# Shared-expert gate projection, its tanh and gating product moved earlier in the software-pipelined token loop, with reordered softmax exponentials and one new semaphore

A Trainium2 kernel in raw Bass, reviewed for correctness before it was run.

## The reference

~~~python
import numpy as np
import jax
import jax.numpy as jnp
def _softmax(x, axis=-1):
    return jax.nn.softmax(x, axis=axis)
def _gelu(x):
    return jax.nn.gelu(x, approximate=True)
def _silu(x):
    return jax.nn.silu(x)
def _sigmoid(x):
    return jax.nn.sigmoid(x)
def _layernorm(x, axis=-1, eps=1e-05):
    m = jnp.mean(x, axis=axis, keepdims=True)
    v = jnp.var(x, axis=axis, keepdims=True)
    return (x - m) / jnp.sqrt(v + eps)
def _scatter_add(tgt, idx, src, axis=0):
    return tgt.at[idx].add(src)
def _segment_sum(src, seg, n):
    return jax.ops.segment_sum(src, seg, n)
kernel_name = 'mk_seq_preln_d1_jaxref_r8_daf3a8'
def setup_inputs(seed: int=0):
    np.random.seed(seed)
    _w = jnp.asarray
    def _L0_attn_setup():
        import jax, jax.numpy as jnp
        import numpy as np
        D_MODEL = 256
        N_HEADS = 16
        HEAD_DIM = D_MODEL // N_HEADS
        WINDOW = 32
        G = 16
        LN_EPS = 1e-05
        def _sparse_mask(T, dtype=jnp.float32):
            i = jnp.arange(T)[:, None]
            j = jnp.arange(T)[None, :]
            band = (j <= i) & (j >= i - WINDOW + 1)
            neg = jnp.array(-jnp.inf, dtype)
            mask = jnp.full((G + T, G + T), neg, dtype)
            mask = mask.at[:G, :].set(0.0)
            mask = mask.at[:, :G].set(0.0)
            mask = mask.at[G:, G:].set(jnp.where(band, jnp.array(0.0, dtype), neg))
            return mask
        key = jax.random.key(seed)
        ks = jax.random.split(key, 6)
        B, T, D = (2, 256, D_MODEL)
        s = 1.0 / np.sqrt(D)
        return {'x': jax.random.normal(ks[0], (B, T, D), jnp.float32), 'global_tokens': jax.random.normal(ks[1], (1, G, D), jnp.float32) * 0.02, 'ln_scale': jnp.ones((D,), jnp.float32), 'ln_bias': jnp.zeros((D,), jnp.float32), 'Wq': jax.random.normal(ks[2], (D, D), jnp.float32) * s, 'Wk': jax.random.normal(ks[3], (D, D), jnp.float32) * s, 'Wv': jax.random.normal(ks[4], (D, D), jnp.float32) * s, 'Wo': jax.random.normal(ks[5], (D, D), jnp.float32) * s}
    _L0_attn_in = _L0_attn_setup()
    def _L0_ffn_setup():
        import jax, jax.numpy as jnp
        import numpy as np
        TOP_K = 6
        CAP_FACTOR = 2
        def _shared_swiglu(x, wg, wu, wd):
            return jax.nn.silu(x @ wg.T) * (x @ wu.T) @ wd.T
        key = jax.random.key(seed)
        ks = jax.random.split(key, 8)
        B, S, D, E, F, FS = (4, 256, 256, 64, 176, 352)
        scale = jnp.float32(0.02)
        return {'hidden_states': jax.random.normal(ks[0], (B, S, D), jnp.float32), 'gate_w': jax.random.normal(ks[1], (E, D), jnp.float32) * scale, 'w_gate': jax.random.normal(ks[2], (E, F, D), jnp.float32) * scale, 'w_up': jax.random.normal(ks[3], (E, F, D), jnp.float32) * scale, 'w_down': jax.random.normal(ks[4], (E, D, F), jnp.float32) * scale, 'sh_gate': jax.random.normal(ks[5], (FS, D), jnp.float32) * scale, 'sh_up': jax.random.normal(ks[6], (FS, D), jnp.float32) * scale, 'sh_down': jax.random.normal(ks[7], (D, FS), jnp.float32) * scale}
    _L0_ffn_in = _L0_ffn_setup()
    _d = {'L0_attn_x': _L0_attn_in['x'], 'L0_attn_global_tokens': _L0_attn_in['global_tokens'], 'L0_attn_ln_scale': _L0_attn_in['ln_scale'], 'L0_attn_ln_bias': _L0_attn_in['ln_bias'], 'L0_attn_Wq': _L0_attn_in['Wq'], 'L0_attn_Wk': _L0_attn_in['Wk'], 'L0_attn_Wv': _L0_attn_in['Wv'], 'L0_attn_Wo': _L0_attn_in['Wo'], 'L0_ffn_gate_w': _L0_ffn_in['gate_w'], 'L0_ffn_w_gate': _L0_ffn_in['w_gate'], 'L0_ffn_w_up': _L0_ffn_in['w_up'], 'L0_ffn_w_down': _L0_ffn_in['w_down'], 'L0_ffn_sh_gate': _L0_ffn_in['sh_gate'], 'L0_ffn_sh_up': _L0_ffn_in['sh_up'], 'L0_ffn_sh_down': _L0_ffn_in['sh_down']}
    _x0 = _d['L0_attn_x']
    _d['L0_attn_x'] = jax.random.normal(jax.random.fold_in(jax.random.key(seed), 1), (1, 2048, 256), dtype=_x0.dtype)
    del _x0
    return _d
def reference(L0_attn_x, L0_attn_global_tokens, L0_attn_ln_scale, L0_attn_ln_bias, L0_attn_Wq, L0_attn_Wk, L0_attn_Wv, L0_attn_Wo, L0_ffn_gate_w, L0_ffn_w_gate, L0_ffn_w_up, L0_ffn_w_down, L0_ffn_sh_gate, L0_ffn_sh_up, L0_ffn_sh_down):
    def _L0_attn_ref(x, global_tokens, ln_scale, ln_bias, Wq, Wk, Wv, Wo):
        import jax, jax.numpy as jnp
        import numpy as np
        D_MODEL = 256
        N_HEADS = 16
        HEAD_DIM = D_MODEL // N_HEADS
        WINDOW = 32
        G = 16
        LN_EPS = 1e-05
        def _sparse_mask(T, dtype=jnp.float32):
            i = jnp.arange(T)[:, None]
            j = jnp.arange(T)[None, :]
            band = (j <= i) & (j >= i - WINDOW + 1)
            neg = jnp.array(-jnp.inf, dtype)
            mask = jnp.full((G + T, G + T), neg, dtype)
            mask = mask.at[:G, :].set(0.0)
            mask = mask.at[:, :G].set(0.0)
            mask = mask.at[G:, G:].set(jnp.where(band, jnp.array(0.0, dtype), neg))
            return mask
        B, T, D = x.shape
        residual = x
        mu = jnp.mean(x, axis=-1, keepdims=True)
        var = jnp.mean(jnp.square(x - mu), axis=-1, keepdims=True)
        xn = (x - mu) * jax.lax.rsqrt(var + LN_EPS) * ln_scale + ln_bias
        g = jnp.broadcast_to(global_tokens, (B, G, D))
        xg = jnp.concatenate([g, xn], axis=1)
        def proj(W):
            return (xg @ W.T).reshape(B, G + T, N_HEADS, HEAD_DIM)
        Q, K, V = (proj(Wq), proj(Wk), proj(Wv))
        scale = HEAD_DIM ** (-0.5)
        scores = jnp.einsum('bqhd,bkhd->bhqk', Q, K) * scale
        scores = scores + _sparse_mask(T, scores.dtype)[None, None]
        attn = jax.nn.softmax(scores, axis=-1)
        out = jnp.einsum('bhqk,bkhd->bqhd', attn, V).reshape(B, G + T, D)
        out = out[:, G:] @ Wo.T
        return out + residual
    def _L0_ffn_ref(hidden_states, gate_w, w_gate, w_up, w_down, sh_gate, sh_up, sh_down):
        import jax, jax.numpy as jnp
        import numpy as np
        TOP_K = 6
        CAP_FACTOR = 2
        def _shared_swiglu(x, wg, wu, wd):
            return jax.nn.silu(x @ wg.T) * (x @ wu.T) @ wd.T
        B, S, D = hidden_states.shape
        E = gate_w.shape[0]
        x = hidden_states.reshape(-1, D)
        N = x.shape[0]
        A = N * TOP_K
        C = CAP_FACTOR * ((A + E - 1) // E)
        scores = jax.nn.softmax(x @ gate_w.T, axis=-1)
        topk_w, topk_idx = jax.lax.top_k(scores, TOP_K)
        topk_w = topk_w / (topk_w.sum(-1, keepdims=True) + 1e-20)
        flat_e = topk_idx.reshape(-1)
        flat_w = topk_w.reshape(-1)
        order = jnp.argsort(flat_e)
        se = flat_e[order]
        st = order // TOP_K
        sw = flat_w[order]
        counts = jnp.bincount(flat_e, length=E)
        offsets = jnp.cumsum(counts) - counts
        pos = jnp.arange(A) - offsets[se]
        valid = pos < C
        pos_c = jnp.minimum(pos, C - 1)
        buf = jnp.zeros((E, C, D), x.dtype).at[se, pos_c].add(jnp.where(valid[:, None], x[st], jnp.zeros((), x.dtype)))
        g = jnp.einsum('ecd,efd->ecf', buf, w_gate)
        u = jnp.einsum('ecd,efd->ecf', buf, w_up)
        eo = jnp.einsum('ecf,edf->ecd', jax.nn.silu(g) * u, w_down)
        gathered = eo[se, pos_c] * (sw * valid.astype(sw.dtype))[:, None]
        y = jnp.zeros_like(x).at[st].add(gathered).reshape(B, S, D)
        return y + _shared_swiglu(hidden_states, sh_gate, sh_up, sh_down)
    x = L0_attn_x
    x = x + _L0_attn_ref(_layernorm(x, axis=-1), L0_attn_global_tokens, L0_attn_ln_scale, L0_attn_ln_bias, L0_attn_Wq, L0_attn_Wk, L0_attn_Wv, L0_attn_Wo)
    x = x + _L0_ffn_ref(_layernorm(x, axis=-1), L0_ffn_gate_w, L0_ffn_w_gate, L0_ffn_w_up, L0_ffn_w_down, L0_ffn_sh_gate, L0_ffn_sh_up, L0_ffn_sh_down)
    return x
_drawn_inputs = setup_inputs
def setup_inputs(seed=0):
    import zlib
    import numpy as np
    out = dict(_drawn_inputs(seed))
    spreads = {'L0_attn_ln_scale': (1.0, 0.2), 'L0_attn_ln_bias': (0.0, 0.1)}
    factors = {'L0_attn_global_tokens': 26.376,
     'L0_ffn_gate_w': 8.0,
     'L0_ffn_w_gate': 8.0,
     'L0_ffn_w_up': 8.0,
     'L0_ffn_w_down': 8.0,
     'L0_ffn_sh_gate': 5.791,
     'L0_ffn_sh_up': 5.729,
     'L0_ffn_sh_down': 5.73}
    for name, (base, spread) in spreads.items():
        noise = np.random.default_rng([zlib.crc32(name.encode()), seed]).standard_normal(out[name].shape)
        drawn = base * np.exp(spread * noise) if base else spread * noise
        out[name] = jnp.asarray(drawn.astype(out[name].dtype))
    for name, factor in factors.items():
        out[name] = (out[name] * factor).astype(out[name].dtype)
    return out
~~~

## The kernel before

This version deadlocked:

~~~text
DeadlockException: Deadlock detected!
simulate(): machine quiescent with 31 timeline(s) still parked — deadlock:
  core 0 I-129: parked on SemWait { wait: SyncWait { sync_type: semaphore, id: 128, ant_name: Some("v_evac"), wait_mode: sem_ge_imm, wait_value: Some(7), wait_reg: None }, receive_overhead_ns: 0 }
  core 0 I-3599: parked on SemWait { wait: SyncWait { sync_type: semaphore, id: 167, ant_name: Some("g_done"), wait_mode: sem_ge_imm, wait_value: Some(1), wait_reg: None }, receive_overhead_ns: 8 }
  core 0 I-3601: parked on DeviceAcquire { device: Engine { engine: Activation, component: WAIT_STAGE }, role: OTHER, parts: DeviceParts { mask: 65535, mode: 0 } }
  core 0 I-4999: parked on SemWait { wait: SyncWait { sync_type: semaphore, id: 169, ant_name: Some("tanh_ready"), wait_mode: sem_ge_imm, wait_value: Some(1), wait_reg: None }, receive_overhead_ns: 7 }
  core 0 I-5001: parked on DeviceAcquire { device: Engine { engine: DVE, component: WAIT_STAGE }, role: OTHER, parts: DeviceParts { mask: 65535, mode: 0 } }
  core 0 I-6607: parked on SemWait { wait: SyncWait { sync_type: semaphore, id: 143, ant_name: Some("var_ready"), wait_mode: sem_ge_imm, wait_value: Some(4), wait_reg: None }, receive_overhead_ns: 8 }
  core 0 I-931: parked on DeviceAcquire { device: Engine { engine: PE, component: WAIT_STAGE }, role: OTHER, parts: DeviceParts { mask: 65535, mode: 0 } }
[cut]
~~~

Parts that the change does not touch are left out, as marked.

~~~python
from contextlib import ExitStack
import concourse.bass as bass
from concourse import mybir
F32 = mybir.dt.float32
BF16 = mybir.dt.bfloat16
I32 = mybir.dt.int32
U32 = mybir.dt.uint32
ALU = mybir.AluOpType
ACT = mybir.ActivationFunctionType
AX = mybir.AxisListType
P = 128
T, D = 2048, 256
NT = T // P
DC = D // P
H, HD, G, WIN = 16, 16, 16, 32
BLK = 64
NB = P // BLK
WK = WIN + BLK
NK = WK + G
RG = 4
NJ = H // RG
HV = HD + 1
EX, TOPK, F, FS = 64, 6, 176, 352
CAP = 2 * ((T * TOPK + EX - 1) // EX)
MAIN = 256
TPE = CAP // P
FT = F - P
W1C = 2 * P + 64 + FT
META = D
ROW = 272
ZW = 2176
ZN = EX * CAP * ROW // (P * ZW)
LN_EPS = 1e-5
SM_SCALE = float(HD) ** -0.5
NEG = -1e30
BIG = 1 << 15
UN = 4
SG = 512
FC = 3
FSP = FC * P
# ... lines 41 to 61 left out
def build(nc, x, glob, ln_s, ln_b, wq, wk, wv, wo, gate, w1, w2, shg, shu, shd, out):
    rows = nc.dram_tensor("expert_rows", (EX * CAP, ROW), F32, kind="Internal").ap()
    acc_a = nc.dram_tensor("acc_a", (T + CAP, D), F32, kind="Internal").ap()
    acc_b = nc.dram_tensor("acc_b", (T + CAP, D), F32, kind="Internal").ap()
    with ExitStack() as ctx:
        def sb(name, shape, dt=F32):
            return ctx.enter_context(nc.sbuf_tensor(name, shape, dt))
        def sem(name):
            return ctx.enter_context(nc.semaphore(name))
        def sem2(name, n=2):
            return [sem(f"{name}{j}") for j in range(n)]
        PS = ctx.enter_context(nc.psum_tensor("PS", [P, 8, 512], F32))
# ... lines 74 to 89 left out
        gate_s = sb("gate_s", [P, DC, EX])
        shg_s = sb("shg_s", [P, DC, FSP])
        shu_s = sb("shu_s", [P, DC, FSP])
        shd_s = sb("shd_s", [P, 3, D])
        XA = sb("XA", [P, NT, D])
        XN = sb("XN", [P, 2, D])
# ... lines 96 to 111 left out
        QT = sb("QT", [P, 2, DC, NB, 2, BLK])
        KW = sb("KW", [P, 2, DC, NB, NK])
        VS = sb("VS", [P, 2, H, HV])
        VW = sb("VW", [P, UN, NB, H, HV])
        SM = sb("SM", [P, 2, H, NK])
        smax = sb("smax", [P, 2, H])
        PT = sb("PT", [P, RG, NJ, P])
        rden = sb("rden", [P, H])
        AO = sb("AO", [P, 2, D])
        AOT = sb("AOT", [P, 2, DC, P])
        X1 = sb("X1", [P, NT, D])
        XR = sb("XR", [P, UN, ROW])
        X2T = sb("X2T", [P, 2, DC, P])
        gmax = sb("gmax", [P, 1])
        gexp = sb("gexp", [P, EX])
# ... lines 127 to 136 left out
        M = sb("M", [P, 2, EX], BF16)
# ... lines 138 to 144 left out
        TH = sb("TH", [P, FC, P])
        SG1 = sb("SG1", [P, FC, P])
        SH = sb("SH", [P, FC, P])
        W1 = sb("W1", [P, UN, DC, W1C])
        W2 = sb("W2", [P, UN, 2, D])
        XG = sb("XG", [P, UN, 2, ROW])
        XET = sb("XET", [P, 2, DC, MAIN])
# ... lines 152 to 155 left out
        SL = sb("SL", [P, 2, 2, MAIN])
        HE = sb("HE", [P, 2, 2, MAIN])
        YE = sb("YE", [P, UN, 2, D])
# ... lines 159 to 165 left out
        x_loaded = sem2("x_loaded", 4)
        dve_0 = sem("dve_0")
        dve_l, pool_l = sem("dve_l"), sem("pool_l")
        norm_ready = sem("norm_ready")
        stat1, stat2 = sem("stat1"), sem("stat2")
        xa_ready, xn_ready, res_ready = sem("xa_ready"), sem("xn_ready"), sem("res_ready")
        tr_done, xt_evac, aot_evac = sem("tr_done"), sem("xt_evac"), sem("aot_evac")
        qk_done, qk_evac = sem("qk_done"), sem("qk_evac")
        vo_done, v_evac, x1_ready = sem("vo_done"), sem("v_evac"), sem("x1_ready")
        vw_loaded = sem2("vw_loaded", UN)
        s_done, s_read = sem("s_done"), sem("s_read")
        max_ready, exp_ready = sem("max_ready"), sem("exp_ready")
        pt_done, pt_evac, pv_done = sem("pt_done"), sem("pt_evac"), sem("pv_done")
        ao_ready, x2_ready = sem("ao_ready"), sem("x2_ready")
        var_ready, rstd_ready = sem("var_ready"), sem("rstd_ready")
        x2t_done, x2t_evac = sem("x2t_done"), sem("x2t_evac")
        gp_done = sem("gp_done")
        gmax_ready, gexp_ready, topi_ready = sem("gmax_ready"), sem("gexp_ready"), sem("topi_ready")
        choice_ready, hot_ready, wts_ready = sem("choice_ready"), sem("hot_ready"), sem("wts_ready")
        m_ready, macc_ready = sem("m_ready"), sem("macc_ready")
        pos_read, pos_ready = sem("pos_read"), sem("pos_ready")
        token_ready = sem("token_ready")
        slot_ready, slot_stored = sem("slot_ready"), sem2("slot_stored", UN)
        cnt_done, cmax_ready = sem("cnt_done"), sem("cmax_ready")
        routed = sem("routed")
        g_done, u_done, tanh_ready = sem("g_done"), sem("u_done"), sem("tanh_ready")
        sh_mul, shd_done, sh_add = sem("sh_mul"), sem("shd_done"), sem("sh_add")
        a_ready, b_ready = sem("a_ready"), sem("b_ready")
        ew_loaded = sem2("ew_loaded", UN)
        idx_ready = sem("idx_ready")
        xg_loaded = sem2("xg_loaded", UN)
        dve_e = sem("dve_e")
        et_done, et_evac = sem("et_done"), sem("et_evac")
        gu_done, gt_done = sem("gu_done"), sem("gt_done")
        silu_ready, h_ready = sem("silu_ready"), sem("h_ready")
        dn_done, y_ready = sem("dn_done"), sem("y_ready")
        y_stored = sem2("y_stored", UN)
        out_stored, out_summed = sem("out_stored"), sem("out_summed")
        cst = sem("cst")
        S_ps = PS[:, 0:4, 0:NJ * NK].rearrange("p g (j k) -> p g j k", j=NJ)
        SM_v = SM[:, :, :, :].rearrange("p t (g j) k -> p t g j k", g=RG)
        PT_ps = PS[0:NK, 0:4, :].rearrange("p g (j q) -> p g j q", j=NJ)
        AOT_ps = PS[:, 4, 0:D].rearrange("p (c q) -> p c q", c=DC)
        XT_ps = PS[:, 4, D:2 * D].rearrange("p (c q) -> p c q", c=DC)
        O_ps = PS[:, 4, 0:H * HV].rearrange("p (h v) -> p h v", h=H)
        X2T_ps = PS[:, 5, 0:D].rearrange("p (c q) -> p c q", c=DC)
        gate_ps = PS[:, 5, D:D + EX]
        pos_ps = PS[:, 5, D + EX:D + 2 * EX]
        cnt_ps = PS[:, 5, D + 2 * EX:D + 3 * EX]
        down_ps = PS[:, 6, 0:D]
        V_ps = PS[:, 6, 0:D]
        WO_ps = PS[:, 6, D:2 * D]
        u_ps = PS[:, 6, 0:FSP].rearrange("p (f t) -> p f t", f=FC)
        Q_ps = PS[:, 7, 0:D].rearrange("p (c q) -> p c q", c=DC)
        K_ps = PS[:, 7, D:2 * D].rearrange("p (c q) -> p c q", c=DC)
        g_ps = PS[:, 7, 0:FSP].rearrange("p (f t) -> p f t", f=FC)
        LB, LP, LC, LD, LE, LF = 1, 2, 3, 4, 5, 6
        def steps(step):
# ... lines 224 to 239 left out
        TAIL = (4, 7)
        NW = 8
        NE = 3
# ... lines 243 to 245 left out
        def _(sp):
# ... lines 247 to 253 left out
            for dst, src in ((wq_s, wq), (wk_s, wk), (wv_s, wv), (gT, glob), (wo_s, wo), (gate_s, gate)):
                sp.dma_start(dst[:, :, :], src.rearrange(chunk, p=P)).then_inc(w_loaded, 16)
            sp.dma_start(shg_s[:, :, 0:FS], shg.rearrange(chunk, p=P)).then_inc(sh_loaded, 16)
            def weights(e, j):
                sp.dma_start(W1[:, j], w1[bass.ds(e, 1)].rearrange("e p c n -> p (e c) n")).then_inc(ew_loaded[j], 16)
# ... lines 259 to 326 left out
        def _(pe):
# ... lines 328 to 338 left out
            def step(s):
                a, b1, b2, c, d1, d2, e1, e2 = (s - k for k in (0, LB, LP, LC, LD, LE, LE, LF))
                if live(b1):
                    pe.wait_ge(qk_evac, b1 + 1)
                    if b1 > 0:
                        pe.wait_ge(s_read, RG * b1)
                    if b1 > 1:
                        pe.wait_ge(pt_evac, RG * (b1 - 1))
                    for half in range(2):
                        for k in range(DC):
                            for w in range(NB):
                                for g in (2 * half, 2 * half + 1):
                                    r = slice(32 * g, 32 * g + 32)
                                    mm = pe.matmul(S_ps[:, g, NB * k + w, :],
                                                   QT[r, b1 % 2, k, w].rearrange("p e q -> p (e q)"),
                                                   KW[r, b1 % 2, k, w, :], start=True, stop=True)
                        mm.then_inc(s_done, 1)
                if live(d1):
                    pe.wait_ge(x2_ready, d1 + 1)
                    if d1 > 0:
                        pe.wait_ge(gexp_ready, d1)
                        pe.wait_ge(topi_ready, d1)
                    if d1 > 1:
                        pe.wait_ge(pos_read, d1 - 1)
                    for k in range(DC):
                        mm = pe.transpose(X2T_ps[:, k, :], XR[:, d1 % UN, k * P:(k + 1) * P], ident[:, :])
                    mm.then_inc(x2t_done, 1)
                if live(e2):
                    pe.wait_ge(sh_mul, e2 + 1)
                    for f in range(FC):
                        mm = pe.matmul(down_ps, SH[:, f, :], shd_s[:, f, :], start=(f == 0), stop=(f == FC - 1))
                    mm.then_inc(shd_done, 1)
                if live(c):
                    pe.wait_ge(ao_ready, c + 1)
                    for k in range(DC):
                        mm = pe.transpose(AOT_ps[:, k, :], AO[:, c % 2, k * P:(k + 1) * P], ident[:, :])
                if live(a):
                    pe.wait_ge(xn_ready, a + 1)
                    if a == 0:
                        pe.wait_ge(glob_evac, 1)
                    else:
                        pe.wait_ge(xt_evac, a)
                    for k in range(DC):
                        mm = pe.transpose(XT_ps[:, k, :], XN[:, a % 2, k * P:(k + 1) * P], ident[:, :])
                if live(a) or live(c):
                    mm.then_inc(tr_done, 1)
                def transposes(n):
                    pe.wait_ge(exp_ready, RG * b2 + n + 1)
                    if live(b1):
                        pe.wait_ge(s_read, RG * b1 + n + 1)
                    if b2 > 0:
                        pe.wait_ge(pt_evac, RG * (b2 - 1) + n + 1)
                    for k in range(NJ):
                        mm = pe.transpose(PT_ps[:, n, k, :], SM[:, b2 % 2, NJ * n + k, :], ident[:, :])
                    mm.then_inc(pt_done, 1)
                if live(b2):
                    transposes(0)
                    transposes(1)
                if live(a) or live(c):
                    if a > 0:
                        pe.wait_ge(v_evac, min(a, NT))
                    if c > 0:
                        pe.wait_ge(x1_ready, c)
# ... lines 402 to 410 left out
                        mm = pe.matmul(WO_ps, AOT[:, c % 2, k, :], wo_s[:, k, :], start=(k == 0), stop=(k == DC - 1))
                if live(a) or live(c):
                    mm.then_inc(vo_done, 1)
                if live(d1):
                    pe.wait_ge(x2t_evac, d1 + 1)
                    for k in range(DC):
                        mm = pe.matmul(gate_ps, X2T[:, d1 % 2, k, :], gate_s[:, k, :], start=(k == 0), stop=(k == DC - 1))
                if live(d2):
                    pe.wait_ge(m_ready, d2 + 1)
                    if d2 > 0:
                        pe.wait_ge(macc_ready, d2)
                    if not live(d1):
                        pe.wait_ge(gexp_ready, NT)
                        pe.wait_ge(topi_ready, NT)
                        pe.wait_ge(pos_read, d2)
                    pe.matmul(pos_ps, tri[:, :], M[:, d2 % 2, :], start=True, stop=False)
                    mm = pe.matmul(pos_ps, ones[:, :], Macc[:, :], start=False, stop=True)
                if live(d1) or live(d2):
                    mm.then_inc(gp_done, 1)
                if live(b2):
                    transposes(2)
                    transposes(3)
                if live(a):
                    if a > 0:
                        pe.wait_ge(qk_evac, a)
                    for ps, w in ((Q_ps, wq_s), (K_ps, wk_s)):
                        for k in range(DC):
                            for m in range(DC):
                                mm = pe.matmul(ps[:, k, :], w[:, m, k * P:(k + 1) * P], xnT[:, a % 2, m, :],
                                               start=(m == 0), stop=(m == DC - 1))
                    mm.then_inc(qk_done, 1)
                if live(e1):
                    pe.wait_ge(qk_evac, min(a + 1, NT))
                    for f in range(FC):
                        for k in range(DC):
                            mm = pe.matmul(g_ps[:, f, :], shg_s[:, k, f * P:(f + 1) * P], X2T[:, e1 % 2, k, :],
                                           start=(k == 0), stop=(k == DC - 1))
                    mm.then_inc(g_done, 1)
                    pe.wait_ge(v_evac, min(a + 1, NT))
                    pe.wait_ge(x1_ready, min(c + 1, NT))
                    if live(e2):
                        pe.wait_ge(sh_add, e2 + 1)
                    for f in range(FC):
                        for k in range(DC):
                            mm = pe.matmul(u_ps[:, f, :], shu_s[:, k, f * P:(f + 1) * P], X2T[:, e1 % 2, k, :],
                                           start=(k == 0), stop=(k == DC - 1))
                    mm.then_inc(u_done, 1)
                if live(b2):
                    pe.wait_ge(xt_evac, min(a + 1, NT))
                    if live(c):
                        pe.wait_ge(aot_evac, c + 1)
                    pe.wait_ge(vw_loaded[b2 % UN], vw_all(b2))
                    for n in range(RG):
                        pe.wait_ge(pt_evac, RG * b2 + n + 1)
                        for k in range(DC):
                            for e in range(2):
                                h = 8 * k + 2 * n + e
                                for q in range(NB):
                                    mm = pe.matmul(O_ps[q * BLK:(q + 1) * BLK, h, :],
                                                   PT[0:NK, n, NB * k + q, e * BLK:(e + 1) * BLK],
                                                   VW[0:NK, b2 % UN, q, h, :], start=True, stop=True)
                        mm.then_inc(pv_done, 1)
            pe.wait_ge(sh_loaded, 16 * 4)
# ... lines 474 to 534 left out
        def _(act):
# ... lines 536 to 553 left out
            a.then_inc(glob_evac, 1)
            def normalise(a):
                if a >= 2:
                    act.wait_ge(tr_done, a - 1)
                act.activation(XN[:, a % 2, :], XA[:, a, :], ACT.Identity,
                               bias=nmean2[:, a:a + 1], scale=rstd2[:, a:a + 1]).then_inc(xn_ready, 1)
            def exps(b, g):
                act.wait_ge(max_ready, 2 * b + g // 2 + 1)
                for k in range(NJ):
                    h = NJ * g + k
                    i = act.activation(SM[:, b % 2, h], SM[:, b % 2, h], ACT.Exp, bias=smax[:, b % 2, h:h + 1])
                i.then_inc(exp_ready, 1)
            def pt_copies(b, first):
                for n in (first, first + 1):
                    act.wait_ge(pt_done, RG * b + n + 1)
                    if b > 0:
                        act.wait_ge(pv_done, RG * (b - 1) + n + 1)
                    act.copy(PT[0:NK, n], PT_ps[:, n]).then_inc(pt_evac, 1)
            def step(s):
                a, b1, b2, c, d1, d2, e1 = (s - k for k in (0, LB, LP, LC, LD, LE, LE))
                if live(d1):
                    act.wait_ge(x2t_done, d1 + 1)
                    if d1 >= 2:
                        act.wait_ge(u_done, d1 - 1)
                    act.copy(X2T[:, d1 % 2], X2T_ps).then_inc(x2t_evac, 1)
                if live(c):
                    act.wait_ge(tr_done, c + LC + 1)
                    if c >= 2:
                        act.wait_ge(vo_done, c + LC - 1)
                    act.copy(AOT[:, c % 2], AOT_ps).then_inc(aot_evac, 1)
                if live(a):
                    act.wait_ge(tr_done, a + 1)
                    if a >= 2:
                        act.wait_ge(vo_done, a - 1)
                        act.wait_ge(qk_done, a - 1)
                    for k in range(DC):
                        i = act.activation(xnT[:, a % 2, k, :], XT_ps[:, k, :], ACT.Identity,
                                           bias=lns[:, 1, k:k + 1], scale=lns[:, 0, k:k + 1])
                    i.then_inc(xt_evac, 1)
                if live(b2):
                    pt_copies(b2, 0)
                if live(a):
                    act.wait_ge(vo_done, a + 1)
                    if a >= 2:
                        act.wait_ge(vw_loaded[(a - 1) % UN], vw_all(a - 1))
                    if live(c):
                        act.wait_ge(x1_ready, c + 1)
                    act.copy(VS[:, a % 2, :, 0:HD], V_ps.rearrange("p (h v) -> p h v", h=H)).then_inc(v_evac, 1)
                if live(b1):
                    exps(b1, 0)
                if live(b2):
                    pt_copies(b2, 2)
                if live(b1):
                    exps(b1, 1)
                if live(d1):
                    act.wait_ge(gmax_ready, d1 + 1)
                    act.wait_ge(topi_ready, d1 + 1)
                    if live(d2):
                        act.wait_ge(pos_read, d2 + 1)
                    if d1 > 0:
                        act.wait_ge(wts_ready, d1)
                    act.activation(etop[:, :], top[:, 0:TOPK], ACT.Exp, bias=gmax[:, 0:1], accum_out=esum[:, 0:1])
                    act.activation(gexp[:, :], gate_ps, ACT.Exp, bias=gmax[:, 0:1],
                                   accum_out=gsum[:, 0:1]).then_inc(gexp_ready, 1)
                if live(e1):
                    act.wait_ge(g_done, e1 + 1)
                    if e1 > 0:
                        act.wait_ge(sh_mul, e1)
                    act.activation(TH[:, :, :], g_ps, ACT.Tanh, scale=0.5).then_inc(tanh_ready, 1)
                if live(a):
                    act.wait_ge(qk_done, a + 1)
                    if a >= 2:
                        act.wait_ge(s_done, 2 * (a - 1))
                    for e in range(2):
                        act.mul(QT[:, a % 2, :, :, e, :], Q_ps.rearrange("p c (k q) -> p c k q", k=NB), parity[:, e:e + 1])
                    if a == 0:
                        act.copy(KW[:, 0, :, 0, 0:WIN], KW[:, 1, :, 1, WK - WIN:WK])
                    else:
                        act.wait_ge(qk_evac, a)
                        act.copy(KW[:, a % 2, :, 0, 0:WIN], KW[:, 1 - a % 2, :, 1, WK - WIN:WK])
                    act.copy(KW[:, a % 2, :, 0, WIN:WK], K_ps[:, :, 0:BLK])
                    act.copy(KW[:, a % 2, :, 1, 0:WK], K_ps[:, :, BLK - WIN:P]).then_inc(qk_evac, 1)
                if live(b1):
                    exps(b1, 2)
                    exps(b1, 3)
                if live(a + 1):
                    normalise(a + 1)
            act.wait_ge(norm_ready, 1)
            normalise(0)
            steps(step)
            act.wait_ge(cmax_ready, 1)
            most = act.value_load(cmax[0:1, 0:1], min_val=0, max_val=T)
            def experts(base, nt):
                n = nt * P
                def silus(e):
                    q = e.odd
                    act.wait_ge(gu_done, e.times(1, base + 1))
                    if base or not e.first(2):
                        act.wait_ge(h_ready, e.times(2, 2 * base - 2))
                    act.activation(SL[:, q, 0, 0:n], PS[:, 2 + q, 0:n], ACT.Silu).then_inc(silu_ready, 1)
                    act.wait_ge(gt_done, e.times(1, base + 1))
                    act.activation(SL[0:FT, q, 1, 0:n], PS[0:FT, TAIL[q], 0:n], ACT.Silu).then_inc(silu_ready, 1)
                def weighted(e):
                    act.wait_ge(dn_done, e.times(1, base + 1))
                    act.wait_ge(idx_ready, e.times(1, base + 1))
                    if base or not e.first(UN):
                        act.wait_ge(y_stored[e.slot], e.turn(16 * nt, base // UN * 32))
                    for t in range(nt):
                        i = act.mul(YE[:, e.slot, t, :], PS[:, 5 + e.odd, t * D:(t + 1) * D], wsel[:, e.slot, t:t + 1])
# ... lines 663 to 676 left out
        def _(dve):
# ... lines 678 to 684 left out
            dve.memset(XR[:, :, :], 0.0)
            dve.memset(shg_s[:, :, FS:FSP], 0.0)
            dve.memset(shu_s[:, :, FS:FSP], 0.0)
            dve.memset(shd_s[FS - 2 * P:P, 2, :], 0.0)
            dve.memset(ones[:, :], 1.0).then_inc(dconst, 1)
            dve.wait_ge(init_done, 1)
            dve.tensor_reduce(parity[:, :], ident[:, :].rearrange("p (b e d) -> p e b d", e=2, d=HD), AX.XY, ALU.add)\
               .then_inc(dconst, 1)
            dve.wait_ge(dconst, 2)
# ... lines 694 to 706 left out
            def rsqrt(link, dst, var, n):
                v, y, t, b = nv[:, 0:n], ny[:, 0:n], nt_[:, 0:n], ni[:, 0:n]
                link(dve.tensor_scalar(v, var, LN_EPS, None, ALU.add))
                link(dve.tensor_scalar(b, v.bitcast(I32), 1, None, ALU.logical_shift_right))
                link(dve.tensor_scalar(y.bitcast(I32), b, -1.0, float(0x5F3759DF), ALU.mult, ALU.add))
                link(dve.tensor_scalar(v, v, -0.5, None, ALU.mult))
                for k in range(3):
                    link(dve.tensor_tensor(t, y, y, ALU.mult))
                    link(dve.tensor_tensor(t, t, v, ALU.mult))
                    link(dve.scalar_tensor_tensor(out=dst if k == 2 else y, in0=t, scalar=1.5, in1=y,
                                                  op0=ALU.add, op1=ALU.mult))
            link0 = Chain(dve_0, Step(0), 0)
            for t in range(NT):
# ... lines 720 to 727 left out
            for t in range(NT):
                dve.tensor_scalar(XA[:, t, :], X1[:, t, :], mv1[:, t, 0:1], rstd1[:, t:t + 1], ALU.subtract, ALU.mult)\
                   .then_inc(xa_ready, 1)
            for t in range(NT):
# ... lines 732 to 738 left out
            dve.scalar_tensor_tensor(out=nmean2[:, :], in0=mv2[:, :, 0], scalar=-1.0, in1=rstd2[:, :],
                                     op0=ALU.mult, op1=ALU.mult).then_inc(norm_ready, 1)
            def split(v):
                return v.rearrange("p (c k) n -> p c k n", c=DC)
# ... lines 743 to 748 left out
                ins.then_inc(sm, 1)
                dve.wait_ge(sm, value)
            def step(s):
                b1, b2, c, d1, d2, e1, e2 = (s - k for k in (LB, LP, LC, LD, LE, LE, LF))
                if live(b1):
                    mk = mask[:, 0 if b1 == 0 else 1]
                    for g in range(RG):
                        if g % 2 == 0:
                            dve.wait_ge(s_done, 2 * b1 + g // 2 + 1)
                        if g == 0 and b1 >= 2:
                            dve.wait_ge(pt_done, RG * (b1 - 1))
                        dve.scalar_tensor_tensor(out=split(SM_v[:, b1 % 2, g]), in0=split(S_ps[:, g]), scalar=SM_SCALE,
                                                 in1=mk.unsqueeze(1).broadcast_to([P, DC, NB, NK]),
                                                 op0=ALU.mult, op1=ALU.add).then_inc(s_read, 1)
                if live(e2):
                    dve.wait_ge(shd_done, e2 + 1)
                    dve.tensor_tensor(X1[:, e2, :], down_ps, X1[:, e2, :], ALU.add).then_inc(sh_add, 1)
                if live(b1):
                    for k in range(2):
                        dve.wait_ge(s_read, RG * b1 + 2 * k + 2)
                        if k == 0 and b1 >= 2:
                            dve.wait_ge(exp_ready, RG * (b1 - 1))
                        h = slice(8 * k, 8 * k + 8)
                        dve.tensor_reduce(smax[:, b1 % 2, h], SM[:, b1 % 2, h, :], AX.X, ALU.max, negate=True)\
                           .then_inc(max_ready, 1)
                if live(c):
                    dve.wait_ge(vo_done, c + LC + 1)
                    if c == 0:
                        dve.wait_ge(res_ready, 4)
                    x1 = X1[:, c, :]
                    signal(dve.tensor_tensor(x1, WO_ps, x1, ALU.add), x1_ready, c + 1)
                    link(dve.bn_stats(stats3[:, :], x1))
                    if c > 0:
                        dve.wait_ge(x2_ready, c)
                    dve.bn_aggr(mv3[:, :], stats3[:, :]).then_inc(var_ready, 1)
                if live(d2):
                    dve.wait_ge(gp_done, d2 + 2)
                    dve.wait_ge(m_ready, d2 + 1)
                    if d2 >= 2:
                        dve.wait_ge(slot_ready, d2 - 1)
                    signal(dve.tensor_tensor(hotp[:, :, :], hot[:, d2 % 2],
                                             pos_ps.unsqueeze(1).broadcast_to([P, TOPK, EX]), ALU.mult), pos_read, d2 + 1)
                if live(d1):
                    idx = XR[:, d1 % UN, META:META + TOPK]
                    dve.wait_ge(gp_done, d1 + 1)
                    if d1 > 0:
                        dve.wait_ge(gexp_ready, d1)
                    link(dve.max(top[:, :], gate_ps))
                    dve.tensor_scalar(gmax[:, :], top[:, 0:1], -1.0, None, ALU.mult).then_inc(gmax_ready, 1)
                    signal(dve.max_index(topi[:, :], top[:, :], gate_ps), topi_ready, d1 + 1)
                if live(d2):
                    signal(dve.tensor_reduce(place[:, d2 % 2, :], hotp[:, :, :], AX.X, ALU.add), pos_ready, d2 + 1)
                if live(d1):
                    link(dve.tensor_copy(idx, topi[:, 0:TOPK]))
                    if d1 >= 2:
                        dve.wait_ge(m_ready, d1 - 1)
                        dve.wait_ge(slot_ready, d1 - 1)
                    dve.tensor_tensor(hot[:, d1 % 2], iota_e[:, :].unsqueeze(1).broadcast_to([P, TOPK, EX]),
                                      idx.unsqueeze(2).broadcast_to([P, TOPK, EX]), ALU.is_equal).then_inc(hot_ready, 1)
                    dve.tensor_scalar(slotf[:, d1 % 2, :], idx, float(CAP), -float(BIG * (CAP - 1)), ALU.mult, ALU.add)\
                       .then_inc(choice_ready, 1)
                if live(c):
                    dve.wait_ge(var_ready, c + 1)
                    dve.wait_ge(rstd_ready, c + 1)
                    if c >= UN:
                        dve.wait_ge(slot_stored[c % UN], 96 * (c // UN))
                    dve.tensor_scalar(XR[:, c % UN, 0:D], X1[:, c, :], mv3[:, 0:1], rstd3[:, 0:1],
                                      ALU.subtract, ALU.mult).then_inc(x2_ready, 1)
                if live(d1):
                    wts = XR[:, d1 % UN, META + TOPK:META + 2 * TOPK]
                    dve.wait_ge(gexp_ready, d1 + 1)
                    link(dve.scalar_tensor_tensor(out=wsum[:, :], in0=gsum[:, :], scalar=1e-20, in1=esum[:, :],
                                                  op0=ALU.mult, op1=ALU.add))
                    link(dve.reciprocal(winv[:, :], wsum[:, :]))
                    dve.tensor_scalar(wts, etop[:, :], winv[:, 0:1], None, ALU.mult).then_inc(wts_ready, 1)
                if live(e1):
                    dve.wait_ge(tanh_ready, e1 + 1)
                    link(dve.scalar_tensor_tensor(out=SG1[:, :, :], in0=TH[:, :, :], scalar=1.0, in1=g_ps,
                                                  op0=ALU.add, op1=ALU.mult))
                    dve.wait_ge(u_done, e1 + 1)
                    if e1 > 0:
                        dve.wait_ge(shd_done, e1)
                    dve.scalar_tensor_tensor(out=SH[:, :, :], in0=SG1[:, :, :], scalar=0.5, in1=u_ps,
                                             op0=ALU.mult, op1=ALU.mult).then_inc(sh_mul, 1)
                if live(b2):
                    dve.wait_ge(pv_done, RG * (b2 + 1))
                    if b2 >= 2:
                        dve.wait_ge(tr_done, b2 - 2 + LC + 1)
                    link(dve.reciprocal(rden[:, :], O_ps[:, :, HD]))
                    dve.tensor_tensor(AO[:, b2 % 2, :].rearrange("p (h v) -> p h v", h=H), O_ps[:, :, 0:HD],
                                      rden[:, :].unsqueeze(2).broadcast_to([P, H, HD]), ALU.mult).then_inc(ao_ready, 1)
            steps(step)
            dve.wait_ge(cnt_done, 1)
            dve.tensor_reduce(cmaxf[:, :], cnt_ps, AX.X, ALU.max).then_inc(dconst, 1)
            dve.wait_ge(dconst, 3)
            dve.tensor_copy(cmax[:, :], cmaxf[:, :]).then_inc(cmax_ready, 1)
            most = dve.value_load(cmax[0:1, 0:1], min_val=0, max_val=T)
            def experts(base, nt, first):
                n = nt * P
                def choices(e):
                    j = e.slot
                    link = Chain(dve_e, e, NE, base * NE)
                    dve.wait_ge(xg_loaded[j], e.turn(16, 16 + base // UN * 16))
                    if base or not e.first(UN):
# ... lines 853 to 856 left out
                    link(dve.scalar_tensor_tensor(out=hh, in0=idx, scalar=iota_e[:, bass.ds(e.times(1), 1)], in1=wts,
                                                  op0=ALU.is_equal, op1=ALU.mult))
                    link(dve.tensor_reduce(wsel[:, j, 0:nt], hh, AX.X, ALU.add))
                    link(dve.scalar_tensor_tensor(out=lost[:, 0:nt], in0=token, scalar=0.0, in1=spare1[:, first:first + nt],
                                                  op0=ALU.is_equal, op1=ALU.mult))
                    dve.scalar_tensor_tensor(out=dest[:, j, 0:nt], in0=lost[:, 0:nt], scalar=-1.0, in1=token,
                                             op0=ALU.add, op1=ALU.add).then_inc(idx_ready, 1)
                    link.end()
                def rows_t(e):
# ... lines 866 to 870 left out
                def products(e):
                    q = e.odd
                    dve.wait_ge(silu_ready, e.times(2, 2 * base + 1))
                    if base or not e.first(2):
                        dve.wait_ge(dn_done, e.times(1, base - 1))
                    dve.tensor_tensor(HE[:, q, 0, 0:n], SL[:, q, 0, 0:n], PS[:, 2 + q, MAIN:MAIN + n], ALU.mult)\
                       .then_inc(h_ready, 1)
                    dve.wait_ge(silu_ready, e.times(2, 2 * base + 2))
                    dve.tensor_tensor(HE[0:FT, q, 1, 0:n], SL[0:FT, q, 1, 0:n], PS[64:64 + FT, TAIL[q], 0:n], ALU.mult)\
                       .then_inc(h_ready, 1)
                def step(e):
# ... lines 882 to 899 left out
        def _(pool):
# ... lines 901 to 928 left out
            for q in range(4):
                n = NT // 4
                pool.wait_ge(xa_ready, n * (q + 1))
                pool.tensor_tensor(X1[:, q * n:(q + 1) * n, :], X1[:, q * n:(q + 1) * n, :], XA[:, q * n:(q + 1) * n, :],
                                   ALU.add).then_inc(res_ready, 1)
            linked = [0]
            def then(ins):
# ... lines 936 to 938 left out
            def step(s):
                c, d1, d2 = s - LC, s - LD, s - LE
                if live(c):
                    pool.wait_ge(var_ready, c + 1)
                    if c > 0:
                        pool.wait_ge(x2_ready, c)
                    then(pool.tensor_scalar(veps[:, :], mv3[:, 1:2], LN_EPS, None, ALU.add))
                    pool.tensor_tensor(rstd3[:, :], veps[:, :], power[:, :], ALU.pow).then_inc(rstd_ready, 1)
                if live(d1):
                    xr = XR[:, d1 % UN, :]
                    pool.wait_ge(hot_ready, d1 + 1)
                    n = TOPK // 2
                    then(pool.tensor_tensor(half[:, :, :], hot[:, d1 % 2, 0:n, :], hot[:, d1 % 2, n:2 * n, :], ALU.add))
                    then(pool.tensor_tensor(half[:, 0, :], half[:, 0, :], half[:, 1, :], ALU.add))
                    if d1 >= 2:
                        pool.wait_ge(macc_ready, d1 - 1)
                    pool.tensor_tensor(M[:, d1 % 2, :], half[:, 0, :], half[:, 2, :], ALU.add).then_inc(m_ready, 1)
                    pool.tensor_copy(xr[:, META + 2 * TOPK:META + 2 * TOPK + 1], token1[:, d1:d1 + 1])\
                        .then_inc(token_ready, 1)
                if live(d2):
                    pool.wait_ge(gp_done, d2 + 2)
                    pool.wait_ge(m_ready, d2 + 1)
                    if d2 > 0:
                        pool.wait_ge(macc_ready, d2)
                    pool.tensor_tensor(Macc[:, :], Macc[:, :], M[:, d2 % 2, :], ALU.add).then_inc(macc_ready, 1)
                    pool.wait_ge(pos_ready, d2 + 1)
                    pool.wait_ge(choice_ready, d2 + 1)
                    pos = place[:, d2 % 2, :]
                    then(pool.tensor_scalar(over[:, :], pos, float(BIG), float(BIG * (CAP - 1)), ALU.mult, ALU.max))
                    then(pool.tensor_tensor(over[:, :], over[:, :], pos, ALU.add))
                    then(pool.tensor_tensor(over[:, :], over[:, :], slotf[:, d2 % 2, :], ALU.add))
                    if d2 >= UN:
                        pool.wait_ge(slot_stored[d2 % UN], 96 * (d2 // UN))
# ... lines 972 to 987 left out
            def added(e, target, nt, base):
                for t in range(nt):
                    pool.indirect_dma_start(target, bass.IndirectOffsetOnAxis(ap=dest[:, e.slot, t:t + 1], axis=0),
                                            YE[:, e.slot, t, :], None, bounds_check=T + CAP - 1, oob_is_err=True,
                                            compute_op=ALU.add).then_inc(y_stored[e.slot], 16)
            def main(e):
                hold(pool, y_ready, e.times(1, 1))
# ... lines 995 to 1021 left out
            pool.dma_start(out.rearrange("(q r) d -> q (r d)", r=8), acc_a[0:T, :].rearrange("(q r) d -> q (r d)", r=8),
                           accum_op=ALU.add, max_dma_last_dim=8192).then_inc(out_summed, 16)
            pool.wait_ge(out_summed, 16)
def kernel(**inputs):
# ... lines 1026 to 1048 left out
    for name, v in data:
        v = _np.ascontiguousarray(v)
        arrays[f"in_{name}"] = v
        args.append(nc.dram_tensor(f"in_{name}", v.shape, _mybir.dt.from_np(v.dtype), kind="ExternalInput").ap())
    args.append(nc.dram_tensor("out", (T, D), F32, kind="ExternalOutput").ap())
# ... lines 1054 to 1057 left out
~~~

## The change

The change breaks the cycle in which the shared expert's gate matmul waited for this step's Q/K evacuation while ScalarE sat in front of that evacuation waiting for the gate's tanh. The gate matmul, Tanh and the `(tanh+1)*g` product now come early in each step, so PSUM bank 7 serves the gate first and Q/K afterwards. A new semaphore, `sg_ready`, marks that VectorE has finished with `g_ps`. The exponentials are redistributed on ScalarE so that its queue reaches the latency-critical evacuations sooner.

~~~diff
--- before.py
+++ after.py
@@ -187,9 +187,10 @@
         token_ready = sem("token_ready")
         slot_ready, slot_stored = sem("slot_ready"), sem2("slot_stored", UN)
         cnt_done, cmax_ready = sem("cnt_done"), sem("cmax_ready")
         routed = sem("routed")
-        g_done, u_done, tanh_ready = sem("g_done"), sem("u_done"), sem("tanh_ready")
+        g_done, u_done = sem("g_done"), sem("u_done")
+        tanh_ready, sg_ready = sem("tanh_ready"), sem("sg_ready")
         sh_mul, shd_done, sh_add = sem("sh_mul"), sem("shd_done"), sem("sh_add")
         a_ready, b_ready = sem("a_ready"), sem("b_ready")
         ew_loaded = sem2("ew_loaded", UN)
         idx_ready = sem("idx_ready")
@@ -367,8 +368,17 @@
                     pe.wait_ge(sh_mul, e2 + 1)
                     for f in range(FC):
                         mm = pe.matmul(down_ps, SH[:, f, :], shd_s[:, f, :], start=(f == 0), stop=(f == FC - 1))
                     mm.then_inc(shd_done, 1)
+                if live(e1):
+                    pe.wait_ge(qk_evac, min(a, NT))
+                    if e1 > 0:
+                        pe.wait_ge(sg_ready, e1)
+                    for f in range(FC):
+                        for k in range(DC):
+                            mm = pe.matmul(g_ps[:, f, :], shg_s[:, k, f * P:(f + 1) * P], X2T[:, e1 % 2, k, :],
+                                           start=(k == 0), stop=(k == DC - 1))
+                    mm.then_inc(g_done, 1)
                 if live(c):
                     pe.wait_ge(ao_ready, c + 1)
                     for k in range(DC):
                         mm = pe.transpose(AOT_ps[:, k, :], AO[:, c % 2, k * P:(k + 1) * P], ident[:, :])
@@ -432,21 +442,17 @@
                     transposes(3)
                 if live(a):
                     if a > 0:
                         pe.wait_ge(qk_evac, a)
+                    if live(e1):
+                        pe.wait_ge(sg_ready, e1 + 1)
                     for ps, w in ((Q_ps, wq_s), (K_ps, wk_s)):
                         for k in range(DC):
                             for m in range(DC):
                                 mm = pe.matmul(ps[:, k, :], w[:, m, k * P:(k + 1) * P], xnT[:, a % 2, m, :],
                                                start=(m == 0), stop=(m == DC - 1))
                     mm.then_inc(qk_done, 1)
                 if live(e1):
-                    pe.wait_ge(qk_evac, min(a + 1, NT))
-                    for f in range(FC):
-                        for k in range(DC):
-                            mm = pe.matmul(g_ps[:, f, :], shg_s[:, k, f * P:(f + 1) * P], X2T[:, e1 % 2, k, :],
-                                           start=(k == 0), stop=(k == DC - 1))
-                    mm.then_inc(g_done, 1)
                     pe.wait_ge(v_evac, min(a + 1, NT))
                     pe.wait_ge(x1_ready, min(c + 1, NT))
                     if live(e2):
                         pe.wait_ge(sh_add, e2 + 1)
@@ -575,8 +581,13 @@
                     act.wait_ge(x2t_done, d1 + 1)
                     if d1 >= 2:
                         act.wait_ge(u_done, d1 - 1)
                     act.copy(X2T[:, d1 % 2], X2T_ps).then_inc(x2t_evac, 1)
+                if live(e1):
+                    act.wait_ge(g_done, e1 + 1)
+                    if e1 > 0:
+                        act.wait_ge(sg_ready, e1)
+                    act.activation(TH[:, :, :], g_ps, ACT.Tanh, scale=0.5).then_inc(tanh_ready, 1)
                 if live(c):
                     act.wait_ge(tr_done, c + LC + 1)
                     if c >= 2:
                         act.wait_ge(vo_done, c + LC - 1)
@@ -591,21 +602,19 @@
                                            bias=lns[:, 1, k:k + 1], scale=lns[:, 0, k:k + 1])
                     i.then_inc(xt_evac, 1)
                 if live(b2):
                     pt_copies(b2, 0)
+                if live(b1):
+                    exps(b1, 0)
                 if live(a):
                     act.wait_ge(vo_done, a + 1)
                     if a >= 2:
                         act.wait_ge(vw_loaded[(a - 1) % UN], vw_all(a - 1))
                     if live(c):
                         act.wait_ge(x1_ready, c + 1)
                     act.copy(VS[:, a % 2, :, 0:HD], V_ps.rearrange("p (h v) -> p h v", h=H)).then_inc(v_evac, 1)
-                if live(b1):
-                    exps(b1, 0)
                 if live(b2):
                     pt_copies(b2, 2)
-                if live(b1):
-                    exps(b1, 1)
                 if live(d1):
                     act.wait_ge(gmax_ready, d1 + 1)
                     act.wait_ge(topi_ready, d1 + 1)
                     if live(d2):
@@ -614,13 +623,8 @@
                         act.wait_ge(wts_ready, d1)
                     act.activation(etop[:, :], top[:, 0:TOPK], ACT.Exp, bias=gmax[:, 0:1], accum_out=esum[:, 0:1])
                     act.activation(gexp[:, :], gate_ps, ACT.Exp, bias=gmax[:, 0:1],
                                    accum_out=gsum[:, 0:1]).then_inc(gexp_ready, 1)
-                if live(e1):
-                    act.wait_ge(g_done, e1 + 1)
-                    if e1 > 0:
-                        act.wait_ge(sh_mul, e1)
-                    act.activation(TH[:, :, :], g_ps, ACT.Tanh, scale=0.5).then_inc(tanh_ready, 1)
                 if live(a):
                     act.wait_ge(qk_done, a + 1)
                     if a >= 2:
                         act.wait_ge(s_done, 2 * (a - 1))
@@ -633,8 +637,9 @@
                         act.copy(KW[:, a % 2, :, 0, 0:WIN], KW[:, 1 - a % 2, :, 1, WK - WIN:WK])
                     act.copy(KW[:, a % 2, :, 0, WIN:WK], K_ps[:, :, 0:BLK])
                     act.copy(KW[:, a % 2, :, 1, 0:WK], K_ps[:, :, BLK - WIN:P]).then_inc(qk_evac, 1)
                 if live(b1):
+                    exps(b1, 1)
                     exps(b1, 2)
                     exps(b1, 3)
                 if live(a + 1):
                     normalise(a + 1)
@@ -770,8 +775,14 @@
                             dve.wait_ge(exp_ready, RG * (b1 - 1))
                         h = slice(8 * k, 8 * k + 8)
                         dve.tensor_reduce(smax[:, b1 % 2, h], SM[:, b1 % 2, h, :], AX.X, ALU.max, negate=True)\
                            .then_inc(max_ready, 1)
+                if live(e1):
+                    dve.wait_ge(tanh_ready, e1 + 1)
+                    if e1 > 0:
+                        dve.wait_ge(sh_mul, e1)
+                    dve.scalar_tensor_tensor(out=SG1[:, :, :], in0=TH[:, :, :], scalar=1.0, in1=g_ps,
+                                             op0=ALU.add, op1=ALU.mult).then_inc(sg_ready, 1)
                 if live(c):
                     dve.wait_ge(vo_done, c + LC + 1)
                     if c == 0:
                         dve.wait_ge(res_ready, 4)
@@ -821,11 +832,9 @@
                                                   op0=ALU.mult, op1=ALU.add))
                     link(dve.reciprocal(winv[:, :], wsum[:, :]))
                     dve.tensor_scalar(wts, etop[:, :], winv[:, 0:1], None, ALU.mult).then_inc(wts_ready, 1)
                 if live(e1):
-                    dve.wait_ge(tanh_ready, e1 + 1)
-                    link(dve.scalar_tensor_tensor(out=SG1[:, :, :], in0=TH[:, :, :], scalar=1.0, in1=g_ps,
-                                                  op0=ALU.add, op1=ALU.mult))
+                    dve.wait_ge(sg_ready, e1 + 1)
                     dve.wait_ge(u_done, e1 + 1)
                     if e1 > 0:
                         dve.wait_ge(shd_done, e1)
                     dve.scalar_tensor_tensor(out=SH[:, :, :], in0=SG1[:, :, :], scalar=0.5, in1=u_ps,
~~~

## The check

The check is the build for the chip, then a run in the instruction-level simulator with its race detector on. The run must end, and the outputs must be finite and agree with the reference within bounds. The ways it can end:

A. it passes
B. a data race: two accesses to the same memory (SBUF, PSUM or DRAM) that nothing orders, a PSUM bank conflict among them
C. a semaphore race: a wait that different increments can meet, or an increment or clear that is not ordered with a wait and can change what the wait sees
D. deadlock or hang: instructions wait on each other for ever, whether the build finds the cycle, the simulator stops, or the run times out
E. NaN or inf turns up in an output or on the way
F. wrong values: finite, but they differ from the reference by more than the check allows
G. a read of memory that was never written or still holds another tile's data, or an access out of bounds
H. the build refuses the kernel: no space, an operand or instruction that the hardware rules do not allow, or a check of the builder such as low-precision accumulation
I. the chip stops the program with an error

## The review, before the run

Notation: step s has a=s, b1=s-1, b2=s-2, c=s-3, d1=s-4, e1=d2=s-5, e2=s-6.

**Old deadlock.** At s=5, PE waited for `qk_evac` 6 before g. ACT waited for `g_done` 1 before it could produce `qk_evac` 6. PE now waits for `qk_evac, min(a, NT)` = 5, which is step 4's evacuation. That edge is gone.

**New cycles, steady state.**
- PE reaches g(e1) after S(b1), X2T(d1) and down(e2). Their waits (among them `qk_evac` s, `x2_ready` d1+1, `gexp_ready` d1, `sh_mul` e2+1) are all met by step s-1.
- ACT runs x2t copy, Tanh, AOT, xnT. Tanh needs only g(e1), and PE issues g before AOT/XT.
- DVE runs S reads, sh_add, the two maxima, SG1, x1. SG1 needs Tanh, and nothing before it needs ACT work of this step.
- PE's Q/K wait `sg_ready, e1 + 1` follows SG1. V/WO needs `aot_evac` and `xt_evac`, both behind a Tanh already satisfied.
- `exps(b1, 0)` ahead of `v_evac` needs `max_ready` 2*b1+1, which depends on S and down only.
- `exps(b1, 1)` after `qk_evac` is consumed only by the next step's transposes.
- u needs `v_evac` and `x1_ready`, then SH needs u. No edge points backwards.

**Ends of the loop.**
- s=5: e1=0, so the `sg_ready, e1` and `sh_mul, e1` waits are skipped.
- s≥NT: a is dead, `min(a, NT)` holds at NT, and the next g is held by `sg_ready, e1`.
- s=NT+4: c and d1 are dead. u waits for `v_evac` NT, `x1_ready` NT and `sh_add` e2+1, all reachable.

**Bank 7 (g_ps, Q_ps, K_ps).** The order is PE g, ACT Tanh (`g_done`), DVE SG1 (`tanh_ready`), PE Q/K (`sg_ready`), ACT QT/KW (`qk_done`), next g (`qk_evac`). ACT and DVE never read it together.

**Bank 6.** down waits for `sh_mul` of the last u. u waits for V (`v_evac`), WO (`x1_ready`) and `sh_add`. V over down needs a `sh_add` wait that must sit in the omitted lines before the WO matmul. The change leaves those lines alone.

**Banks 0–5.** Their waits are unchanged, and the moved exponentials touch only SBUF.

**SBUF reuse.**
- TH: rewritten after `sg_ready, e1`, read after `tanh_ready`.
- SG1: rewritten after `sh_mul, e1`. It is read after `dve.wait_ge(sg_ready, e1 + 1)`, which replaces the removed link; the Vector engine page says a same-engine read-after-write needs a semaphore.
- SH: written after `shd_done, e1`, read after `sh_mul`.
- X2T[e1%2]: ACT overwrites it one step later, behind `u_done, d1 - 1`, and u follows g on PE. This step's copy goes to the other parity.
- SM and smax: `max_ready` and `exp_ready` counts and group order 0..3 are unchanged.

**Removed `link`.** Other hazards that might have leaned on it:
- wsum/winv are covered through ACT's wait on `wts_ready`.
- rden is covered because PE waits for `ao_ready` before the O matmuls that raise `pv_done`.
- mv3 and stats3 have `x2_ready` and `var_ready`.

The visible `link` calls carry no explicit counts, so one call fewer should not shift later waits, though the helper's body is not shown.

**Semaphores.** `sg_ready` is incremented once per e1, on DVE only; every wait is a monotone count. Going by ids 128 to 169 in the deadlock message, the declarations end near 200, below 256.

**Numerics.** `0.5*(1+tanh(g/2))*g*u` equals silu(g)*u. The padded columns have zero weights, so their product is 0. Accumulation groups within a bank are sequential, so `start` clearing a bank's written bits harms nothing.

**After the loop.** The last readers of bank 7 precede `sh_mul` NT, which PE waits for before the last down.

**Least trust.** The bank 6 hand-off from `down_ps` to `V_ps`, and the tail and expert phases, which the deadlocked run never reached.

A 84%, B 6%, C 1%, D 4%, E 1%, F 2%, G 1%, H 1%, I 0%.

Forecast: A.

## The result

The version failed with a data race.

~~~text
RaceCondition: Single-core race (core 0)
READ(cmax) without proper synchronization with prior op WRITE(cmax) which is DVE instruction #538, but this READ is only synchronized with DVE instructions through #537.
Prior Instruction I-5878 : DVE TensorCopy wait:S[dconst]>=3 out=[dt.int32@cmax_set:[[1, 128], [1, 1]]] in=[dt.float32@cmaxf_set:[[1, 128], [1, 1]]]  update:S[cmax_ready]++1
Current Instruction I-5880 : DVE TensorLoad out=[R[DVE_tmp_load_cmax_5879]] in=[dt.int32@cmax_set:[[1, 1], [1, 1]]] 
~~~

## The repair

A later version passed the same check. Against the failing version:

~~~diff
--- before.py
+++ after.py
@@ -845,18 +845,19 @@
                         dve.wait_ge(tr_done, b2 - 2 + LC + 1)
                     link(dve.reciprocal(rden[:, :], O_ps[:, :, HD]))
                     dve.tensor_tensor(AO[:, b2 % 2, :].rearrange("p (h v) -> p h v", h=H), O_ps[:, :, 0:HD],
                                       rden[:, :].unsqueeze(2).broadcast_to([P, H, HD]), ALU.mult).then_inc(ao_ready, 1)
             steps(step)
             dve.wait_ge(cnt_done, 1)
             dve.tensor_reduce(cmaxf[:, :], cnt_ps, AX.X, ALU.max).then_inc(dconst, 1)
             dve.wait_ge(dconst, 3)
             dve.tensor_copy(cmax[:, :], cmaxf[:, :]).then_inc(cmax_ready, 1)
+            dve.wait_ge(cmax_ready, 1)
             most = dve.value_load(cmax[0:1, 0:1], min_val=0, max_val=T)
             def experts(base, nt, first):
                 n = nt * P
                 def choices(e):
                     j = e.slot
                     link = Chain(dve_e, e, NE, base * NE)
                     dve.wait_ge(xg_loaded[j], e.turn(16, 16 + base // UN * 16))
                     if base or not e.first(UN):
                         dve.wait_ge(y_stored[j], e.turn(16 * nt, base // UN * 32))
~~~

## Why

The fault lies in the few VectorE lines after the token loop, which the change did not touch:

`dve.tensor_reduce(cmaxf[:, :], cnt_ps, AX.X, ALU.max).then_inc(dconst, 1)`
`dve.wait_ge(dconst, 3)`
`dve.tensor_copy(cmax[:, :], cmaxf[:, :]).then_inc(cmax_ready, 1)`
`most = dve.value_load(cmax[0:1, 0:1], min_val=0, max_val=T)`

The first hand-off is ordered. Before the loop, `dconst` gets one increment from the `ones` memset and one from the `parity` reduction. The reduction into `cmaxf` gives the third, so `dve.wait_ge(dconst, 3)` holds the copy until `cmaxf` has been written.

The second hand-off is not ordered. The copy writes `cmax` and raises `cmax_ready` on completion, but VectorE never waits for that increment before `value_load` reads `cmax`. Both instructions sit on one engine, and only program order separates them.

The message shows this count. The prior instruction is the `TensorCopy` with `wait:S[dconst]>=3` and `update:S[cmax_ready]++1`, DVE instruction #538. The current one is the `TensorLoad` from `cmax` into a register, ordered only "with DVE instructions through #537". The last wait VectorE passed was the one for `dconst` 3, raised by the reduction just before the copy. That fits a limit of #537, one short of the write.

ScalarE reads the same word correctly: `act.wait_ge(cmax_ready, 1)` stands before its own `value_load`. VectorE lacked the matching wait.

The fault was already in the previous version, where these lines are the same. There a wait for `tanh_ready` 1 was parked. Its only visible waiter is VectorE's `dve.wait_ge(tanh_ready, e1 + 1)` with e1=0, which is step 5 of the loop. VectorE therefore never reached the tail. The change removed the deadlock, VectorE ran through all its steps, and the race detector met the tail, which the previous version's run had not reached.

The repair is one line, `dve.wait_ge(cmax_ready, 1)`, between the copy and the load. `cmax_ready` gets its single visible increment from that copy on completion, so the wait cannot pass before `cmax` has been written. This is a real ordering of the read after the write, so it cures the fault and does more than silence the check. ScalarE's wait on the same semaphore is unaffected, because `wait_ge` takes nothing from the count.

Nothing in the change caused the failure. The moved gate matmul, Tanh and gating product, the `sg_ready` semaphore and the reordered exponentials all stay in the version that passed, which differs from the failing one by that single wait. That run also shows that these parts and the expert phase meet the check.

The evidence does not settle which value the early load would have returned. It also does not show how `most` is used later, since those lines are left out.

## On a chip

Harm is possible on a chip: the load could take an old `cmax` into the register, so that VectorE's `most` would differ from the one ScalarE reads after its wait. The Trainium skill, page "VectorE: DVE Perf Modes", reports stale same-engine reads after writes measured on trn2 when no semaphore separates the two. Those measurements are of operands of VectorE and ScalarE compute instructions, not of a load into a register, so harm for this exact pair is inferred and not shown.

## The review in hindsight

The review gave B 6% and forecast A. Its step "**After the loop.** The last readers of bank 7 precede `sh_mul` NT" checked one PSUM bank there and nothing else. It left the SBUF hand-offs in the printed tail lines unchecked.

The review had stated the needed rule for `SG1`: "a same-engine read-after-write needs a semaphore". Its paragraph on the removed `link` then listed other same-engine hazards, but only ones inside the loop.

Applied to the four printed tail lines, the rule shows the gap before any run. `cmaxf` has `dve.wait_ge(dconst, 3)` between writer and reader, while `cmax` has nothing. ScalarE's `act.wait_ge(cmax_ready, 1)` before its own load made the missing twin visible.

The review did name "the tail and expert phases, which the deadlocked run never reached" as among the least trusted places. It stopped at naming them and did not trace the lines. Its analysis of the moved gate path held: the repaired version keeps that path and passes.

## What to carry to other kernels

When a change clears a deadlock, the lines past the old stopping point were not tested by the deadlocked run, so review those unchanged lines as if they were new. For each same-engine write followed by a read, a register load included, find the wait or explicit drain that orders the read after the writer's completion, such as a wait on the writer's own increment. If a value is loaded on several engines, check that each has its wait, the engine that produced the value too.
